# Group-normalised ReLU linear attention with position term, output projection and residual

A Trainium2 kernel in raw Bass, and a series of changes to it. Each change is traced through the code, then its result is given.

The kernel goes through 16 batches of 256 channels by 6400 tokens, in twelve blocks of 512 tokens and one of 256. The sync engine moves data with DMAs; ScalarE normalises and applies ReLU, the vector engine forms statistics, low parts and residuals, GpSimd forms further low parts, key sums and scaled queries, and TensorE transposes and multiplies into the eight banks of `banks8`. The stages are skewed: a block's query is taken two steps after its keys, and most of a batch's outputs are formed while the next batch runs, with a separate ending for the last batch. Ring buffers hold `q`, `hl`, `xn`, `zb`, `posb` and `xr`, and counting semaphores such as `u_ready`, `uh_ready` and `ul_ready`, with each engine's instruction order, order every write against the reads before and after it.

## The inputs

The reference program's inputs, by name, type and shape:

~~~text
x: float32 [16, 256, 80, 80]
L0_conv_qkv_w: float32 [768, 256]
L0_conv_qkv_b: float32 [768]
L0_conv_pos_enc: float32 [1, 6400, 256]
L0_conv_proj_w: float32 [256, 256]
L0_conv_proj_b: float32 [256]
~~~

## The kernel

This version passes the check below. Parts that the changes do not touch are left out, as marked.

~~~python
from contextlib import ExitStack
import numpy as np
import concourse.bass as bass
from concourse import mybir
B, C, H, W = 16, 256, 80, 80
N = H * W
HEADS = 8
HD = C // HEADS
P = 128
CC = C // P
GROUP = C // 32
BLK = 512
HALF = BLK // 2
TILES = HALF // P
NBLK = 1 + N // BLK
LAST = NBLK - 1
NHB = N // HALF
HPC = P // HD
GRP1 = 16
QSLOTS = 13
WIN = 12
GN_EPS = 1e-5
Z_EPS = 1e-6
def build(nc, x, wqk_d, wv_d, pw_d, bq_d, bk_d, bv_d, pb_d, pos, ident_d, gavg_d, hmask_d, bmask_d, esel_d, posb_d, y):
    F32 = mybir.dt.float32
    F32R = mybir.dt.float32r
    ALU = mybir.AluOpType
    ACT = mybir.ActivationFunctionType
    AX = mybir.AxisListType
    ctx = ExitStack()
    with ctx:
        def sb(name, shape, dt=F32):
            return ctx.enter_context(nc.sbuf_tensor(name, shape, dt))
        def ps(name, shape):
            return ctx.enter_context(nc.psum_tensor(name, shape, F32))
        def sem(name):
            return ctx.enter_context(nc.semaphore(name))
# ... lines 38 to 79 left out
        grs = sb("grs", [P, CC])
        rstd = sb("rstd", [P, CC])
        nbias = sb("nbias", [P, CC])
        banks8 = ps("banks8", [P, 8, BLK])
        psG = banks8[:, 0:2, :]
        psX = banks8[:, 2:5, :]
        psT = banks8[:, 5, :]
        psK = banks8[:, 6:8, :]
        pairs = (psK, banks8[:, 4:6, :])
        zd = nc.dram_tensor("z_rows", (2, P, BLK), F32, kind="Internal").ap()
        g_loaded = sem("g_loaded")
        w_loaded = sem("w_loaded")
        late_loaded = sem("late_loaded")
        x_last = [sem(f"x_last{i}") for i in range(8)]
        y_last = [sem(f"y_last{i}") for i in range(8)]
        z_last = [sem(f"z_last{i}") for i in range(5)]
        x_first = [sem(f"x_first{i}") for i in range(4)]
        xs_landed = [sem(f"xs_landed{i}") for i in range(3)]
        xa_landed = [sem(f"xa_landed{i}") for i in range(3)]
        xr_landed = [sem(f"xr_landed{i}") for i in range(4)]
        y_stored = [sem(f"y_stored{i}") for i in range(4)]
        pos_landed = [sem(f"pos_landed{i}") for i in range(3)]
        pos_stored = [sem(f"pos_stored{i}") for i in range(3)]
        pos_added = sem("pos_added")
        w_high = sem("w_high")
        w_low = sem("w_low")
        bvm_ready = sem("bvm_ready")
        bpb_done = sem("bpb_done")
        setup_done = sem("setup_done")
        first_stats = sem("first_stats")
        stats_done = sem("stats_done")
# ... lines 111 to 160 left out
        def size(t):
            return HALF if t == LAST else BLK
        def tokens(t):
            return bass.ds(t * BLK, size(t))
        def x_part(b, t):
            return x[b, :, :, tokens(t)].rearrange("c p n -> p c n")
        def halves(t):
            return (2 * t,) if t == LAST else (2 * t, 2 * t + 1)
        def tail_or(tail, ring, t, slots):
            return tail if t == LAST else ring[:, t % slots]
        def xs_of(t):
            return tail_or(xs_tail[:], xs, t, 2)
        def xa_of(t):
            return tail_or(xa_tail[:], xa, t, 2)
        def xr_of(t):
            return tail_or(xr_tail[:], xr, t, 3)
        def last_of(t):
            if t == LAST:
                return xs_tail[:]
            return (xs[:, 0], xs[:, 1], xa[:, 0], xa[:, 1], xr[:, 0], xr[:, 1], xr[:, 2])[t % 7]
        def last_slot(t):
            return 7 if t == LAST else t % 7
        def last_no(t):
            return 16 if t == LAST else 16 * (t // 7 + 1)
        def res_of(n, t):
            return last_of(t) if n == B - 1 else xr_of(t)
        def hl_of(t):
            return tail_or(hl_tail[:], hl, t, 4)
        def q_of(n, t):
            if (n, t) == (B - 1, LAST - 1):
                return posb[:, 0:CC]
            return q_tail[:, n % 2] if t == LAST else q[:, ((NBLK - 1) * n + t) % QSLOTS]
        def q_gone(n, t):
            return (n - 2, LAST) if t == LAST else divmod((NBLK - 1) * n + t - QSLOTS, NBLK - 1)
        def xn_of(n, t):
            return xn[:, (NBLK * n + t) % 2, :, 0:size(t)]
        def par(n, h):
            return (NHB * n + h) % 2
        def zb_of(n, t):
            return zb[:, (NBLK * n + t) % 2, :, 0:size(t)]
        def half_no(n, h):
            return NHB * n + h + 1
        def blk_no(n, t):
            return NBLK * n + t + 1
        def two_no(n, t, m):
            return CC * (NBLK * n + t) + m + 1
        def landed2(n, t):
            return 16 * (n + 1) if t == LAST else 16 * ((NBLK - 1) // 2 * n + t // 2 + 1)
        def landed3(n, t):
            return 16 * (n + 1) if t == LAST else 16 * ((NBLK - 1) // 3 * n + t // 3 + 1)
        def pos_slot(n, h):
            return (NHB * n + h) % 3
        def pos_no(n, h):
            return 16 * ((NHB * n + h) // 3 + 1)
        def zb_no(n, t):
            return 16 * HPC * ((NBLK * n + t) // 2 + 1)
        def slot2(t):
            return 2 if t == LAST else t % 2
        def slot3(t):
            return 3 if t == LAST else t % 3
        def wait(eng, s, v):
            if v > 0:
                eng.wait_ge(s, v)
        def first(n):
            return n == 0
        def has_out(n, t):
            return n > 1 or (n == 1 and t >= 3)
        def has_u(n, t):
            return n > 1 or (n == 1 and t >= 2)
        def has_zb(n, t):
            return n > 1 or (n == 1 and t >= 1)
        def back(n, t, k):
            return (n - 1, t - k) if t >= k else (n - 2, t + NBLK - k)
        def out_of(n, t):
            return back(n, t, 3)
        def u_of(n, t):
            return back(n, t, 2)
        def zb_at(n, t):
            return back(n, t, 1)
        def q_at(n, t):
            return (n, t - 2) if t >= 2 else (n - 1, t + NBLK - 2)
        def has_q(n, t):
            return n > 0 or t >= 2
        def stats_at(n, t):
            if first(n):
                plan = ((0, 1), (2, 3), (4, 5), (6,), (7,), (8,), (9,), (10,), (11, 12))
            else:
                plan = ((5,), (), (6,), (), (7,), (8,), (9,), (10, 11), (12,))
            ahead = ((0,), (1, 2), (3,), (4,))
            found = [(n + 1, s) for s in plan[t]] if t < 9 else [(n + 2, s) for s in ahead[t - 9]]
            return [(sn, s) for sn, s in found if sn < B]
        block = ctx.enter_context(nc.Block())
        @block.sync
        def _(sp):
# ... lines 255 to 257 left out
            def load_xa(n, t):
                sp.dma_start(xa_of(t), x_part(n, t)).then_inc(xa_landed[slot2(t)], 16)
            def load_xs(n, t):
                sp.dma_start(xs_of(t), x_part(n, t)).then_inc(xs_landed[slot2(t)], 16)
            def load_last(t):
                s = last_slot(t)
                if t in (4, 5, 6):
                    sp.wait_ge(y_stored[t - 4], landed3(B - 2, t + 5))
                elif 7 <= t < LAST:
                    sp.wait_ge(y_last[s], last_no(t) - 16)
                sp.dma_start(last_of(t), x_part(B - 1, t)).then_inc(x_last[s], 16)
            def store_last(t):
                sp.wait_ge(out_ready, two_no(B - 1, t, CC - 1))
                sp.dma_start(y[B - 1, :, :, tokens(t)].rearrange("c p n -> p c n"), last_of(t)).then_inc(y_last[last_slot(t)], 16)
            def load_xr(n, t):
                if t == LAST:
                    wait(sp, y_stored[3], 16 * n)
                else:
                    wait(sp, y_stored[t % 3], landed3(n, t) - 16)
                sp.dma_start(xr_of(t), x_part(n, t)).then_inc(xr_landed[slot3(t)], 16)
            def store_y(n, t):
                wait(sp, out_ready, two_no(n, t, CC - 1))
                sp.dma_start(y[n, :, :, tokens(t)].rearrange("c p n -> p c n"), xr_of(t)).then_inc(y_stored[slot3(t)], 16)
            def load_pos(n, h):
                if n == 1:
                    sp.wait_ge(pos_stored[h % 3], pos_no(0, h))
                src = pos if first(n) else posb_d
                sp.dma_start(posb[:, pos_slot(n, h), :], src[h, :, :]).then_inc(pos_landed[pos_slot(n, h)], 16)
# ... lines 286 to 298 left out
            def store_z(n, g):
                if n > 0:
                    t = 7 if g == 0 else LAST
                    sp.wait_ge(zb_landed[(NBLK * (n - 1) + t) % 2], zb_no(n - 1, t))
                sp.wait_ge(rc_ready, 4 * n + 2 * g + 2)
                sp.dma_start(zd[g], zt[:, g, :]).then_inc(z_stored[g], 16)
            def z_rows(t):
                r = 32 * (t % 4) + 8 * (t % 8 // 4)
                return zd[t // 8, r:r + 8, 0:size(t)].rearrange("(c h) n -> h c n", c=CC)
            def load_zb(n, t):
                wait(sp, u_ready, blk_no(n, t) - 2)
                sp.wait_ge(z_stored[t // 8], 16 * (n + 1))
                for h in range(HPC):
                    sp.dma_start(zb_of(n, t)[32 * h:32 * h + 32], z_rows(t)[h].partition_broadcast(HD)).then_inc(
                        zb_landed[(NBLK * n + t) % 2], 16)
            def load_z_last(t):
                if t == 0:
                    sp.wait_ge(t_done, half_no(B - 1, 2 * LAST))
                    sp.wait_ge(xl_ready, half_no(B - 1, 2 * LAST))
                elif t == 2:
                    sp.wait_ge(ks_done, NHB * B)
                elif t == 3:
                    sp.wait_ge(u_ready, blk_no(B - 2, LAST))
                elif t >= 5:
                    sp.wait_ge(u_ready, blk_no(B - 1, t - 5))
                sp.wait_ge(z_stored[t // 8], 16 * B)
                for h in range(HPC):
                    sp.dma_start(z_places[t % 5][32 * h:32 * h + 32, :, 0:size(t)], z_rows(t)[h].partition_broadcast(HD)).then_inc(
                        z_last[t % 5], 16)
            def next_xs(n, s):
                wait(sp, stats_done, blk_no(n - 1, s))
                if s < LAST - 2:
                    load_xs(n, s + 2)
                elif s < LAST and n + 1 < B:
                    load_xs(n + 1, s + 2 - LAST)
            def next_xa(n, t):
                wait(sp, xn_ready, blk_no(n, t))
                if t < LAST - 2:
                    load_xa(n, t + 2)
                elif t < LAST and n + 1 < B:
                    load_xa(n + 1, t + 2 - LAST)
            def step(n, t):
                if has_zb(n, t):
                    load_xr(*zb_at(n, t))
                next_pos(n, 2 * t)
                if t != 1 and has_zb(n, t):
                    load_zb(*zb_at(n, t))
                for sn, s in stats_at(n, t):
                    next_xs(sn, s)
                if t == 5 and n + 1 < B:
                    wait(sp, stats_done, NBLK * n)
                    load_xs(n + 1, LAST)
                if n == B - 1 and t == 1:
                    sp.wait_ge(stats_done, NBLK * (B - 1))
                    for i in (0, 1, LAST):
                        load_last(i)
                if first(n) and t == 3:
                    load_xa(1, 0)
                    load_xa(1, 1)
                if t == 8 and not first(n):
                    wait(sp, xn_ready, NBLK * n)
                    load_xa(n, LAST)
                if not first(n) and t < LAST:
                    next_xa(n, t + 1)
                elif n + 1 < B and t == LAST:
                    next_xa(n + 1, 0)
                if t < LAST:
                    next_pos(n, 2 * t + 1)
                if has_out(n, t) and (n, t) != (B - 1, LAST):
                    store_y(*out_of(n, t))
                if t == 1 and not first(n):
                    store_z(n - 1, 0)
                    load_zb(n - 1, 0)
                if t == 5 and not first(n):
                    store_z(n - 1, 1)
            def batch(n):
                for t in range(NBLK):
                    step(n, t)
            for t in range(NBLK):
                if t >= 4:
                    sp.wait_ge(x_first[t % 4], 16 * (t // 4))
                sp.dma_start(q_of(0, t), x_part(0, t)).then_inc(x_first[t % 4], 16)
                if t == 3:
                    sp.dma_start(gavg[:], gavg_d).then_inc(g_loaded, 16)
# ... lines 383 to 391 left out
                load_xs(1, t)
            for n in range(B):
                if n == 1:
                    sp.wait_ge(setup_done, 1)
                    sp.wait_ge(w_low, 1)
                batch(n)
            load_xr(B - 2, LAST)
            load_zb(B - 2, LAST)
            for t in (2, 3):
                sp.wait_ge(xn_ready, blk_no(B - 1, t + 8))
                load_last(t)
            store_z(B - 1, 0)
            for t in range(5):
                load_z_last(t)
            store_y(B - 2, LAST - 3)
            store_y(B - 2, LAST - 2)
            store_z(B - 1, 1)
            load_last(4)
            load_last(5)
            store_y(B - 2, LAST - 1)
            load_z_last(5)
            load_last(6)
            store_y(B - 2, LAST)
            load_z_last(6)
            for t in range(NBLK):
                if t + 7 < NBLK:
                    load_z_last(t + 7)
                store_last(t)
                if 7 <= t + 5 < LAST:
                    load_last(t + 5)
            for s in range(3):
                sp.wait_ge(y_stored[s], 16 * (NBLK - 1) // 3 * (B - 1))
            sp.wait_ge(y_stored[3], 16 * (B - 1))
            for t in range(5, NBLK):
                sp.wait_ge(y_last[last_slot(t)], last_no(t))
        @block.tensor
        def _(pe):
            mm = nc.tensor.matmul
            def gn_group_mean(n):
                pe.wait_ge(g_loaded, 16)
                if n == 1:
                    pe.wait_ge(setup_done, 1)
                pe.wait_ge(gn_step, 10 * n + 1)
                mm(psX[:, 1, 0:CC], gavg[:], mv[:, :, 0], start=True, stop=True).then_inc(gn_mean, 1)
            def gn_group_var(n):
                pe.wait_ge(gn_step, 10 * n + 4)
                mm(psX[:, 1, 0:CC], gavg[:], gvar[:], start=True, stop=True).then_inc(gn_var, 1)
            def transpose_and_k(n, h):
                t, tok = h // 2, h % 2 * HALF
                pe.wait_ge(xh_ready, blk_no(n, t))
                wait(pe, xtl_ready, half_no(n, h) - 1)
                for i in range(TILES):
# ... lines 444 to 469 left out
            def query(n, t, m, bank):
                query_to(n, t, m, psX[:, bank, 0:size(t)])
# ... lines 472 to 492 left out
            def output(n, t, u, banks, bank_free):
                k = size(t)
                mw = mhl_last if n == B - 1 else mhl
                pe.wait_ge(ul_ready, blk_no(n, t))
                if t == 0:
                    pe.wait_ge(ml_ready, n + 1)
# ... lines 499 to 521 left out
            def m_product(n, bank):
                pe.wait_ge(kvm_ready, n + 1)
                for c in range(CC):
                    last = mm(bank[:, c * C:(c + 1) * C], kvm[:, c, :], pw[:, c, :], start=True, stop=True)
                last.then_inc(m_done, 1)
# ... lines 527 to 557 left out
            def step(n, t):
                transpose_and_k(n, 2 * t)
                if t:
                    gram(n, 2 * t - 1)
                elif not first(n):
                    gram(n - 1, NHB - 1)
                if (n, t) == (B - 1, LAST):
                    return
                if has_q(n, t):
                    query_a(n, t)
                if has_out(n, t):
                    out_step(n, t, uhl)
                if t < LAST:
                    transpose_and_k(n, 2 * t + 1)
                    if t == 0 and not first(n):
                        wait(pe, out_ready, two_no(n - 2, LAST - 2, CC - 1))
                        key_sums(n - 1, psX[:, 1])
                    gram(n, 2 * t)
                if has_q(n, t):
                    query_b(n, t)
                if t == 0 and not first(n):
                    kv_product(n - 1, psX[:, 1])
                    pe.wait_ge(q_saved, two_no(*q_at(n, t), 0))
                    denominators(n - 1, 0, psX[:, 2])
                if t == 1 and not first(n):
                    wait(pe, out_ready, two_no(n - 2, LAST - 1, CC - 1))
                    m_product(n - 1, psX[:, 1])
                if t == 2 and not first(n):
                    pe.wait_ge(q_saved, two_no(*q_at(n, t), 0))
                    denominators(n - 1, 1, psX[:, 2])
                if first(n) and t == 6:
                    bias_product()
                if t in (9, 10) and n + 1 < B:
                    if not first(n):
                        on, ot = out_of(n, t)
                        pe.wait_ge(out_ready, two_no(on, ot, CC - 1))
                    if t == 9:
                        gn_group_mean(n + 1)
                    else:
                        gn_group_var(n + 1)
            def batch(n):
                for t in range(NBLK):
                    step(n, t)
            def bias_product():
                pe.wait_ge(bvm_ready, 1)
                for c in range(CC):
                    last = mm(psX[:, 1, c * C:(c + 1) * C], bvm[:, c, :], pw[:, c, :], start=True, stop=True)
                last.then_inc(bpb_done, 1)
            def finish(n):
                q2, q1, q0 = LAST - 2, LAST - 1, LAST
                def free(s, v):
                    return lambda: pe.wait_ge(s, v)
                def out_left(t, u, free0, free1):
                    output(n - 2, t, u, psX[:, 0:2], lambda m: (free0, free1)[m]())
# ... lines 612 to 649 left out
        def _(dve):
# ... lines 651 to 658 left out
            def gn_offsets(n):
# ... lines 660 to 663 left out
                dve.wait_ge(gn_step, 10 * n + 2)
                v.tensor_tensor(gtmp[:], gdev[:], gdev[:], ALU.mult).then_inc(gn_step, 1)
                dve.wait_ge(gn_step, 10 * n + 3)
                v.tensor_tensor(gvar[:], gtmp[:], mv[:, :, 1], ALU.add).then_inc(gn_step, 1)
            def gn_variance(n):
                dve.wait_ge(gn_var, n + 1)
                v.tensor_scalar(gvar[:], psX[:, 1, 0:CC], GN_EPS, None, ALU.add).then_inc(gn_step, 1)
            def gn_rstd(n):
                dve.wait_ge(gn_sqrt, n + 1)
                v.reciprocal(grs[:], gtmp[:]).then_inc(gn_step, 1)
                dve.wait_ge(gn_step, 10 * n + 6)
                v.tensor_tensor(gdev[:], grs[:], grs[:], ALU.mult).then_inc(gn_step, 1)
                dve.wait_ge(gn_step, 10 * n + 7)
                v.tensor_tensor(gdev[:], gdev[:], gvar[:], ALU.mult).then_inc(gn_step, 1)
                dve.wait_ge(gn_step, 10 * n + 8)
                v.tensor_scalar(gdev[:], gdev[:], -0.5, 1.5, ALU.mult, ALU.add).then_inc(gn_step, 1)
                dve.wait_ge(gn_step, 10 * n + 9)
                wait(dve, xn_ready, NBLK * n)
                v.tensor_tensor(rstd[:], grs[:], gdev[:], ALU.mult).then_inc(gn_step, 1)
                dve.wait_ge(gn_step, 10 * n + 10)
                v.scalar_tensor_tensor(out=nbias[:], in0=gmean[:], scalar=-1.0, in1=rstd[:],
                                       op0=ALU.mult, op1=ALU.mult).then_inc(gn_ready, 1)
            def block_stats(n, t):
                if t == 0:
                    dve.wait_ge(gn_step, 10 * (n - 1) + 1)
                dve.wait_ge(xs_landed[slot2(t)], landed2(n - 1, t))
                for c in range(CC):
                    last = v.bn_stats(stats[:, c, t, :], xs_of(t)[:, c, :])
                last.then_inc(stats_done, 1)
            def x_low_t(n, h):
                hp = par(n, h)
                dve.wait_ge(xth_ready, half_no(n, h))
                v.tensor_tensor(xt[:, hp, 1, :, :].rearrange("p i n -> p (i n)"), psT,
                                xt[:, hp, 0, :, :].rearrange("p i n -> p (i n)"), ALU.subtract).then_inc(xtl_ready, 1)
            def key_add(n, h):
                s = pos_slot(n, h)
                if first(n):
                    dve.wait_ge(pos_added, h + 1)
                else:
                    dve.wait_ge(pos_landed[s], pos_no(n, h))
                dve.wait_ge(k_done, half_no(n, h))
                v.tensor_tensor(psK[:, par(n, h), :], psK[:, par(n, h), :], posb[:, s, :], ALU.add).then_inc(kt_ready, 1)
            def key_low(n, h):
                hp = par(n, h)
                dve.wait_ge(kh_ready, half_no(n, h))
                v.scalar_tensor_tensor(out=kk[:, hp, :, 1, :], in0=psK[:, hp, :].rearrange("p (i n) -> p i n", i=TILES),
                                       scalar=0.0, in1=kk[:, hp, :, 0, :].bitcast(F32),
                                       op0=ALU.max, op1=ALU.subtract).then_inc(kl_ready, 1)
            def residual(n, t, banks):
                k = size(t)
                if n == B - 1:
                    dve.wait_ge(x_last[last_slot(t)], last_no(t))
                else:
                    dve.wait_ge(xr_landed[slot3(t)], landed3(n, t))
                for m in range(CC):
                    dve.wait_ge(o_done, two_no(n, t, CC - 1 if t == LAST else m))
                    src = banks[:, 0, m * HALF:m * HALF + k] if t == LAST else banks[:, m, 0:k]
                    xs_ = res_of(n, t)[:, m, :]
                    v.scalar_tensor_tensor(out=xs_, in0=src, scalar=pb[:, m:m + 1], in1=xs_,
                                           op0=ALU.add, op1=ALU.add).then_inc(out_ready, 1)
            def g_total(n):
                dve.wait_ge(gl_copied, n + 1)
                v.tensor_tensor(mt[:], psG[:, :, 0:C], mt[:], ALU.add).then_inc(gt_ready, 1)
            def key_scale(n, bank):
                dve.wait_ge(ksum_done, n + 1)
                v.tensor_tensor(swin[:, :, WIN:WIN + HPC], hmask[:].unsqueeze(1).broadcast_to([P, CC, HPC]),
                                bank[:, 0:CC].unsqueeze(2).broadcast_to([P, CC, HPC]),
                                ALU.mult).then_inc(swin_ready, 1)
                v.tensor_copy(ksc[:], bank[:, 0:CC]).then_inc(ksc_ready, 1)
            def kv_masked(n, bank):
                dve.wait_ge(kv_done, n + 1)
                kvt = bank[:, 0:CC * P].rearrange("p (c n) -> p c n", c=CC)
                for h in range(HPC):
                    d = slice(h * HD, (h + 1) * HD)
                    last = v.tensor_copy(kvm[d, :, d], kvt[d, :, d])
                last.then_inc(kvm_ready, 1)
            def m_total(n, bank):
                dve.wait_ge(m_done, n + 1)
                for c in range(CC):
                    last = v.scalar_tensor_tensor(out=mt[:, c, :], in0=bpb[:, c, :], scalar=ksc[:, c:c + 1],
                                                  in1=bank[:, c * C:(c + 1) * C], op0=ALU.mult, op1=ALU.add)
                last.then_inc(m_sum, 1)
            def m_low(n):
                dve.wait_ge(mh_ready, n + 1)
                mw = mhl_last if n == B - 1 else mhl
                v.tensor_tensor(mw[:, 1, :, :], mt[:], mw[:, 0, :, :], ALU.subtract).then_inc(ml_ready, 1)
            def invert(n, g, parts=(0, 1)):
                dve.wait_ge(zt_ready, 2 * n + g + 1)
                for i in parts:
                    v.reciprocal(zt[:, g, i * HALF:(i + 1) * HALF], zt[:, g, i * HALF:(i + 1) * HALF]).then_inc(rc_ready, 1)
            def step(n, t):
                junction = not first(n)
                if t == 1 and junction:
                    kv_masked(n - 1, psX[:, 1])
                x_low_t(n, 2 * t)
                key_add(n, 2 * t)
                if t == 1 and junction:
                    invert(n - 1, 0)
                if t == 2 and junction:
                    m_total(n - 1, psX[:, 1])
                for sn, s in stats_at(n, t):
                    block_stats(sn, s)
                key_low(n, 2 * t)
                if t == 0 and junction:
                    g_total(n - 1)
                if has_out(n, t) and (n, t) != (B - 1, LAST):
                    on, ot = out_of(n, t)
                    residual(on, ot, psX[:, 0:2])
                if t in (3, 4) and junction:
                    invert(n - 1, 1, (t - 3,))
                if t < LAST:
                    x_low_t(n, 2 * t + 1)
                    key_add(n, 2 * t + 1)
                    if t == 0 and junction:
                        key_scale(n - 1, psX[:, 1])
                    if t == 2 and junction:
                        m_low(n - 1)
                    key_low(n, 2 * t + 1)
                if n + 1 < B:
                    if t == 8:
                        gn_channels(n + 1)
                    if t == 9:
                        gn_offsets(n + 1)
                    if t == 10:
                        gn_variance(n + 1)
                    if t == 11:
                        gn_rstd(n + 1)
                if first(n):
                    late_setup(t)
            def late_setup(t):
                if t == 2:
                    dve.wait_ge(late_loaded, 16 * 6)
                if t == 5:
                    for c in range(CC):
                        last = v.tensor_scalar(bvm[:, c, :], bmask, bv[:, c:c + 1], None, ALU.mult)
                    last.then_inc(bvm_ready, 1)
                if t == 7:
                    dve.wait_ge(bpb_done, 1)
                    v.tensor_copy(bpb[:].rearrange("p c n -> p (c n)"), psX[:, 1, :]).then_inc(setup_done, 1)
            def batch(n):
                for t in range(NBLK):
                    step(n, t)
            def u_low(n, t):
                dve.wait_ge(uh_ready, blk_no(n, t))
                u = u_last_of[t % 7]
                v.tensor_tensor(u[:, 1, :, 0:size(t)], pairs[t % 2][:, :, 0:size(t)], u[:, 0, :, 0:size(t)],
                                ALU.subtract).then_inc(ul_ready, 1)
            def finish(n):
                key_scale(n - 1, psT)
                g_total(n - 1)
                invert(n - 1, 0)
                residual(n - 2, LAST - 3, psX[:, 0:2])
                kv_masked(n - 1, psT)
                invert(n - 1, 1)
                residual(n - 2, LAST - 2, psX[:, 0:2])
                m_total(n - 1, psT)
                m_low(n - 1)
                residual(n - 2, LAST - 1, psX[:, 0:2])
                u_low(n - 1, 0)
                residual(n - 2, LAST, psX[:, 0:2])
                u_low(n - 1, 1)
                for t in range(NBLK):
                    if t + 2 < NBLK:
                        u_low(n - 1, t + 2)
                    residual(n - 1, t, psX[:, 0:2] if t % 2 else psG)
            v.memset(ones, 1.0)
            v.memset(zeps, Z_EPS)
            v.memset(kvm[:], 0.0)
            v.memset(swin[:], 0.0)
            def first_x(t):
                dve.wait_ge(x_first[t % 4], 16 * (t // 4 + 1))
                for c in range(CC):
                    last = v.bn_stats(stats[:, c, t, :], q_of(0, t)[:, c, :])
                last.then_inc(first_stats, 1)
            for t in range(NBLK):
# ... lines 839 to 847 left out
        def _(act):
            a = nc.scalar.activation
            def gn_root(n):
                act.wait_ge(gn_step, 10 * n + 5)
                a(gtmp[:], gvar[:], ACT.Sqrt).then_inc(gn_sqrt, 1)
            def normalise(n, t):
                src = q_of(0, t) if first(n) else xa_of(t)
                if not first(n):
                    act.wait_ge(xa_landed[slot2(t)], landed2(n - 1, t))
                act.wait_ge(gn_ready, n + 1)
                used = NHB * n + (2 * t - 2 if t else -1)
                wait(act, t_done, used)
                wait(act, xl_ready, used)
                for c in range(CC):
                    last = a(xn_of(n, t)[:, c, :], src[:, c, :], ACT.Identity,
                             bias=nbias[:, c:c + 1], scale=rstd[:, c:c + 1])
                last.then_inc(xn_ready, 1)
            def xn_high(n, t):
                if t == LAST:
                    wait(act, q_done, two_no(n - 1, LAST, 1))
                elif t >= 4:
                    act.wait_ge(q_done, two_no(n, t - 4, 1))
                else:
                    wait(act, q_done, two_no(n - 1, t + 8, 1))
                act.wait_ge(xn_ready, blk_no(n, t))
                a(hl_of(t)[:, 0, :, :], xn_of(n, t), ACT.Copy).then_inc(xh_ready, 1)
            def x_high_t(n, h):
                act.wait_ge(t_done, half_no(n, h))
                wait(act, g_done, half_no(n, h) - 2)
                a(xt[:, par(n, h), 0, :, :].rearrange("p i n -> p (i n)"), psT, ACT.Copy).then_inc(xth_ready, 1)
            def key_high(n, h):
                wait(act, g_done, half_no(n, h) - 2)
                act.wait_ge(kt_ready, half_no(n, h))
                a(kk[:, par(n, h), :, 0, :], psK[:, par(n, h), :].rearrange("p (i n) -> p i n", i=TILES),
                  ACT.Relu).then_inc(kh_ready, 1)
            def key_keep(n, h):
                wait(act, ks_done, half_no(n, h) - 2)
                act.wait_ge(kl_ready, half_no(n, h))
                a(kt[:, par(n, h), :], psK[:, par(n, h), :], ACT.Relu).then_inc(kr_ready, 1)
            def save_q(n, t, m, bank):
                save_from(n, t, m, psX[:, bank, 0:size(t)])
            def save_from(n, t, m, src):
                if m == 0:
                    if (n, t) == (B - 1, LAST - 1):
                        act.wait_ge(kt_ready, NHB * B)
                    else:
                        wait(act, ul_ready, blk_no(*q_gone(n, t)))
                act.wait_ge(q_done, two_no(n, t, m))
                a(q_of(n, t)[:, m, :], src, ACT.Relu, bias=bq[:, m:m + 1]).then_inc(q_saved, 1)
            def u_high(n, t, u, used):
                act.wait_ge(u_ready, blk_no(n, t))
                wait(act, o_done, used)
                a(u[:, 0, :, 0:size(t)], q_of(n, t), ACT.Copy).then_inc(uh_ready, 1)
            def u_step(n, t):
                un, ut = u_of(n, t)
                u_high(un, ut, uhl, two_no(un, ut, 1) - CC)
            def g_copy(n):
                act.wait_ge(g_done, NHB * (n + 1))
                wait(act, ml_ready, n)
                if first(n):
                    act.wait_ge(pos_added, NHB)
                a(mt[:], psG[:, :, C:2 * C], ACT.Copy).then_inc(gl_copied, 1)
            def z_plus(n, g, bank):
                act.wait_ge(den_done, 2 * n + g + 1)
                wait(act, z_stored[g], 16 * n)
                a(zt[:, g, :], bank, ACT.Identity, bias=zeps).then_inc(zt_ready, 1)
            def m_high(n):
                act.wait_ge(m_sum, n + 1)
                wait(act, o_done, CC * NBLK * n)
                a(mhl[:, 0, :, :], mt[:], ACT.Copy).then_inc(mh_ready, 1)
            def m_high_last():
                act.wait_ge(m_sum, B)
                act.wait_ge(q_done, two_no(B - 1, LAST, 1))
                a(mhl_last[:, 0, :, :], mt[:], ACT.Copy).then_inc(mh_ready, 1)
            def first_step(t):
                x_high_t(0, 2 * t)
                key_high(0, 2 * t)
                normalise(0, t + 1)
                x_high_t(0, 2 * t + 1)
                key_keep(0, 2 * t)
                xn_high(0, t + 1)
                if has_q(0, t):
                    save_q(*q_at(0, t), 0, 2)
                key_high(0, 2 * t + 1)
                key_keep(0, 2 * t + 1)
                if has_q(0, t):
                    save_q(*q_at(0, t), 1, 0)
                if t == 10:
                    gn_root(1)
            def step(n, t):
                if first(n) and t < LAST:
                    first_step(t)
                    return
                if t in (1, 3) and not first(n):
                    z_plus(n - 1, t // 2, psX[:, 2])
                x_high_t(n, 2 * t)
                if t == 0 and not first(n):
                    g_copy(n - 1)
                if t == LAST and n + 1 < B:
                    normalise(n + 1, 0)
                    xn_high(n + 1, 0)
                key_high(n, 2 * t)
                if has_q(n, t):
                    save_q(*q_at(n, t), 0, 2)
                key_keep(n, 2 * t)
                if (n, t) == (B - 1, LAST):
                    return
                if t < LAST:
                    normalise(n, t + 1)
                    xn_high(n, t + 1)
                if t == 2 and not first(n):
                    m_high(n - 1)
                if t < LAST:
                    x_high_t(n, 2 * t + 1)
                    key_high(n, 2 * t + 1)
                    key_keep(n, 2 * t + 1)
                if has_q(n, t):
                    save_q(*q_at(n, t), 1, 0)
                if has_u(n, t):
                    u_step(n, t)
                if t == 10 and n + 1 < B:
                    gn_root(n + 1)
            def batch(n):
                for t in range(NBLK):
                    step(n, t)
            def finish(n):
                q2, q1, q0 = LAST - 2, LAST - 1, LAST
                def u_left(t, u, s, v):
                    act.wait_ge(s, v)
                    act.wait_ge(u_ready, blk_no(n - 2, t))
                    a(u[:, 0, :, 0:size(t)], q_of(n - 2, t), ACT.Copy).then_inc(uh_ready, 1)
                def u_last(t):
                    act.wait_ge(u_ready, blk_no(n - 1, t))
                    if t == 0:
                        act.wait_ge(zt_ready, 2 * n)
# ... lines 983 to 985 left out
                    else:
                        act.wait_ge(ul_ready, blk_no(n - 1, t - 2))
                    a(pairs[t % 2][:, :, 0:size(t)], q_of(n - 1, t), ACT.Copy)
                    if t == 0:
                        act.wait_ge(q_done, two_no(n - 1, q2, 1))
# ... lines 991 to 996 left out
                    else:
                        act.wait_ge(o_done, two_no(n - 1, t - 7, 1))
                    a(u_last_of[t % 7][:, 0, :, 0:size(t)], q_of(n - 1, t), ACT.Copy).then_inc(uh_ready, 1)
                g_copy(n - 1)
                save_q(n - 1, q2, 1, 0)
                save_q(n - 1, q1, 0, 2)
                z_plus(n - 1, 0, psK[:, 0, :])
                save_from(n - 1, q1, 1, psK[:, 1, :])
# ... lines 1005 to 1016 left out
            a(wqk[:, 0, :, :], wqk_raw, ACT.Copy).then_inc(w_high, 1)
            normalise(0, 0)
            xn_high(0, 0)
            for n in range(B):
                batch(n)
            finish(B)
        @block.gpsimd
        def _(pool):
            g = nc.gpsimd
            def xn_low(n, t):
                pool.wait_ge(xh_ready, blk_no(n, t))
                for h in halves(t):
                    s = slice(h % 2 * HALF, h % 2 * HALF + HALF)
                    g.tensor_tensor(hl_of(t)[:, 1, :, s], xn_of(n, t)[:, :, s], hl_of(t)[:, 0, :, s],
                                    ALU.subtract).then_inc(xl_ready, 1)
            def key_sum(n, h):
                if h == 0:
                    return
                both = kacc[:].rearrange("p i n -> p (i n)")
                pool.wait_ge(kr_ready, half_no(n, h))
                if h == 1:
                    wait(pool, ksum_done, n)
                    g.tensor_tensor(both, kt[:, 0, :], kt[:, 1, :], ALU.add).then_inc(ks_done, 2)
                else:
                    wait(pool, ks_done, half_no(n, h) - 1)
                    g.tensor_tensor(both, both, kt[:, par(n, h), :], ALU.add).then_inc(ks_done, 1)
            def pos_add(h):
                s = pos_slot(0, h)
                both = posb[:, s, :].rearrange("p (i n) -> p i n", i=TILES)
                pool.wait_ge(pos_landed[s], pos_no(0, h))
                g.tensor_tensor(both, both, bk_b[:], ALU.add).then_inc(pos_added, 1)
            def scale_last(t):
                pool.wait_ge(z_last[t % 5], 16 * HPC * (t // 5 + 1))
                g.tensor_tensor(q_of(B - 1, t), q_of(B - 1, t), z_places[t % 5][:, :, 0:size(t)], ALU.mult).then_inc(u_ready, 1)
            def scale(n, t):
                pool.wait_ge(zb_landed[(NBLK * n + t) % 2], zb_no(n, t))
                g.tensor_tensor(q_of(n, t), q_of(n, t), zb_of(n, t), ALU.mult).then_inc(u_ready, 1)
            def u_low(n, t, u):
                pool.wait_ge(uh_ready, blk_no(n, t))
                g.tensor_tensor(u[:, 1, :, 0:size(t)], q_of(n, t), u[:, 0, :, 0:size(t)], ALU.subtract).then_inc(ul_ready, 1)
            def step(n, t):
                if first(n) and t < LAST:
                    pos_add(2 * t + 2)
                    xn_low(0, t + 1)
                    key_sum(0, 2 * t)
                    if t < LAST - 1:
                        pos_add(2 * t + 3)
                    key_sum(0, 2 * t + 1)
                    return
                if has_out(n, t):
                    u_low(*out_of(n, t), uhl)
                key_sum(n, 2 * t)
                if t < LAST:
                    xn_low(n, t + 1)
                elif n + 1 < B:
                    xn_low(n + 1, 0)
                if has_u(n, t):
                    scale(*u_of(n, t))
                if t < LAST:
                    key_sum(n, 2 * t + 1)
            def batch(n):
                for t in range(NBLK):
                    step(n, t)
            pool.wait_ge(w_high, 1)
            g.tensor_tensor(wqk[:, 1, :, :], wqk_raw, wqk[:, 0, :, :], ALU.subtract).then_inc(w_low, 1)
            pos_add(0)
            xn_low(0, 0)
            pos_add(1)
            for n in range(B):
                batch(n)
            for t in (LAST - 1, LAST):
                scale(B - 2, t)
            for t, u in ((LAST - 2, hl[:, 0]), (LAST - 1, hl[:, 1]), (LAST, uhl)):
                u_low(B - 2, t, u)
            for t in range(NBLK):
                scale_last(t)
def kernel(**inputs):
# ... lines 1094 to 1124 left out
    args = [nc.dram_tensor(name, a.shape, f32, kind="ExternalInput").ap() for name, a in arrays.items()]
    posb = nc.dram_tensor("pos_plus_bk", (NHB, P, TILES * C), f32, kind="Internal").ap()
    y = nc.dram_tensor("y", (B, CC, P, N), f32, kind="ExternalOutput").ap()
# ... lines 1128 to 1131 left out
~~~

## The check

Each version is built for the chip and then run in the instruction-level simulator with its race detector on. The run must end, and the outputs must be finite and agree with the reference within bounds. A version can fail by a data race (a PSUM bank conflict among them), a semaphore race, a deadlock, NaN or inf, wrong values, a read of memory that it has not written, or a refusal by the build. The simulator fills memory that was never written with NaN and refuses most reads of bytes that still belong to an earlier tile.

## Change 1, to the kernel above

This one passes the check and is taken as given; some later changes start from it.

~~~diff
--- before.py
+++ after.py
@@ -709,6 +709,9 @@
                 v.scalar_tensor_tensor(out=kk[:, hp, :, 1, :], in0=psK[:, hp, :].rearrange("p (i n) -> p i n", i=TILES),
                                        scalar=0.0, in1=kk[:, hp, :, 0, :].bitcast(F32),
                                        op0=ALU.max, op1=ALU.subtract).then_inc(kl_ready, 1)
+            def scale(n, t):
+                dve.wait_ge(zb_landed[(NBLK * n + t) % 2], zb_no(n, t))
+                v.tensor_tensor(q_of(n, t), q_of(n, t), zb_of(n, t), ALU.mult).then_inc(u_ready, 1)
             def residual(n, t, banks):
                 k = size(t)
                 if n == B - 1:
~~~

## Change 2, on top of change 1

~~~diff
--- before.py
+++ after.py
@@ -404,19 +404,21 @@
             for t in range(5):
                 load_z_last(t)
             store_y(B - 2, LAST - 3)
+            load_last(4)
             store_y(B - 2, LAST - 2)
             store_z(B - 1, 1)
-            load_last(4)
+            load_z_last(5)
+            store_y(B - 2, LAST - 1)
             load_last(5)
-            store_y(B - 2, LAST - 1)
-            load_z_last(5)
+            load_z_last(6)
+            store_y(B - 2, LAST)
+            load_z_last(7)
             load_last(6)
-            store_y(B - 2, LAST)
-            load_z_last(6)
+            load_z_last(8)
             for t in range(NBLK):
-                if t + 7 < NBLK:
-                    load_z_last(t + 7)
                 store_last(t)
+                if t + 9 < NBLK:
+                    load_z_last(t + 9)
                 if 7 <= t + 5 < LAST:
                     load_last(t + 5)
             for s in range(3):
@@ -780,6 +782,7 @@
                     if t == 0 and junction:
                         key_scale(n - 1, psX[:, 1])
                     if t == 2 and junction:
+                        scale(*u_of(n, t))
                         m_low(n - 1)
                     key_low(n, 2 * t + 1)
                 if n + 1 < B:
@@ -817,9 +820,10 @@
                 invert(n - 1, 0)
                 residual(n - 2, LAST - 3, psX[:, 0:2])
                 kv_masked(n - 1, psT)
-                invert(n - 1, 1)
+                invert(n - 1, 1, (0,))
                 residual(n - 2, LAST - 2, psX[:, 0:2])
                 m_total(n - 1, psT)
+                invert(n - 1, 1, (1,))
                 m_low(n - 1)
                 residual(n - 2, LAST - 1, psX[:, 0:2])
                 u_low(n - 1, 0)
@@ -962,12 +966,13 @@
                     m_high(n - 1)
                 if t < LAST:
                     x_high_t(n, 2 * t + 1)
+                if has_u(n, t):
+                    u_step(n, t)
+                if t < LAST:
                     key_high(n, 2 * t + 1)
                     key_keep(n, 2 * t + 1)
                 if has_q(n, t):
                     save_q(*q_at(n, t), 1, 0)
-                if has_u(n, t):
-                    u_step(n, t)
                 if t == 10 and n + 1 < B:
                     gn_root(n + 1)
             def batch(n):
@@ -1053,6 +1058,7 @@
                 g.tensor_tensor(q_of(B - 1, t), q_of(B - 1, t), z_places[t % 5][:, :, 0:size(t)], ALU.mult).then_inc(u_ready, 1)
             def scale(n, t):
                 pool.wait_ge(zb_landed[(NBLK * n + t) % 2], zb_no(n, t))
+                pool.wait_ge(u_ready, blk_no(n, t) - 1)
                 g.tensor_tensor(q_of(n, t), q_of(n, t), zb_of(n, t), ALU.mult).then_inc(u_ready, 1)
             def u_low(n, t, u):
                 pool.wait_ge(uh_ready, blk_no(n, t))
@@ -1066,15 +1072,15 @@
                         pos_add(2 * t + 3)
                     key_sum(0, 2 * t + 1)
                     return
-                if has_out(n, t):
-                    u_low(*out_of(n, t), uhl)
                 key_sum(n, 2 * t)
+                if (n, t) == (B - 1, LAST):
+                    return
                 if t < LAST:
                     xn_low(n, t + 1)
                 elif n + 1 < B:
                     xn_low(n + 1, 0)
                 if has_u(n, t):
-                    scale(*u_of(n, t))
+                    u_low(*u_of(n, t), uhl)
                 if t < LAST:
                     key_sum(n, 2 * t + 1)
             def batch(n):
~~~

The change reorders the sync engine's final loads, calls the vector `scale` at `t == 2`, splits an `invert`, and moves `u_step` and GpSimd's `u_low` earlier, the latter replacing `scale` there. Two things are to be checked: whether every block gets one `scale`, so that `u_ready` reaches each awaited count, and whether each `load_z_last` wait is met without a DMA queued behind it.

The vector `scale` is called in one place, under `if t == 2 and junction`, where `u_of(n, 2)` is block (n - 1, 0). GpSimd's step now calls `u_low` in its place; `scale(B - 2, t)` and `scale_last` follow all batches. Batch 1 therefore gives `u_ready` one increment, for block (0, 0).

In step (1, 3) ScalarE's `u_step` takes block (0, 1) and waits for `blk_no(0, 1)` = 2. The next vector `scale` stands in step (2, 2), behind `key_low(1, 7)`, which waits for `kh_ready` 33. That count comes from `key_high(1, 7)`, which ScalarE issues after the waiting `u_step`. GpSimd stops too: `u_low(0, 1)` needs `uh_ready` 2 from the same `u_step`.

The `load_z_last` calls stand behind `batch(n)` on the sync engine. In step (1, 4) that engine calls `load_zb(0, 3)`, whose `wait(sp, u_ready, blk_no(n, t) - 2)` also asks for 2, so none of them is reached. ScalarE waits for the vector engine and the vector engine for ScalarE: a deadlock.

Verdict: it deadlocks.

Result: the version deadlocked.

~~~text
DeadlockException: Deadlock detected!
simulate(): machine quiescent with 36 timeline(s) still parked — deadlock:
  core 0 I-23387: parked on SemWait { wait: SyncWait { sync_type: semaphore, id: 173, ant_name: Some("kh_ready"), wait_mode: sem_ge_imm, wait_value: Some(33), wait_reg: None }, receive_overhead_ns: 7 }
  core 0 I-23389: parked on DeviceAcquire { device: Engine { engine: DVE, component: WAIT_STAGE }, role: OTHER, parts: DeviceParts { mask: 65535, mode: 0 } }
  core 0 I-23391: parked on DeviceAcquire { device: Engine { engine: DVE, component: WAIT_STAGE }, role: OTHER, parts: DeviceParts { mask: 65535, mode: 0 } }
  core 0 I-28812: parked on SemWait { wait: SyncWait { sync_type: semaphore, id: 194, ant_name: Some("u_ready"), wait_mode: sem_ge_imm, wait_value: Some(2), wait_reg: None }, receive_overhead_ns: 4 }
[cut]
~~~

## Change 3, on top of change 1

~~~diff
--- before.py
+++ after.py
@@ -404,19 +404,21 @@
             for t in range(5):
                 load_z_last(t)
             store_y(B - 2, LAST - 3)
+            load_last(4)
             store_y(B - 2, LAST - 2)
             store_z(B - 1, 1)
-            load_last(4)
+            load_z_last(5)
+            store_y(B - 2, LAST - 1)
             load_last(5)
-            store_y(B - 2, LAST - 1)
-            load_z_last(5)
+            load_z_last(6)
+            store_y(B - 2, LAST)
+            load_z_last(7)
             load_last(6)
-            store_y(B - 2, LAST)
-            load_z_last(6)
+            load_z_last(8)
             for t in range(NBLK):
-                if t + 7 < NBLK:
-                    load_z_last(t + 7)
                 store_last(t)
+                if t + 9 < NBLK:
+                    load_z_last(t + 9)
                 if 7 <= t + 5 < LAST:
                     load_last(t + 5)
             for s in range(3):
~~~

The change reorders the sync engine's final DMAs, issuing `load_last(4)` and `load_z_last(5)` onward earlier, and `load_last(5)` and `load_last(6)` later. Two things are to be checked: whether each `load_last` overwrites an `xr` slot only after its `store_y` has completed, and whether the `u_ready` waits in `load_z_last` are met without any DMA queued behind them.

`last_of` puts blocks 4, 5 and 6 into `xr[:, 0]`, `xr[:, 1]` and `xr[:, 2]`, and `load_last` first awaits `landed3(B - 2, t + 5)` = 16 * (56 + 3 + 1) = 960 on `y_stored[t - 4]`. Each slot is stored four times a batch over 15 batches, 60 stores of 16, the last being block 9, 10 or 11 of batch 14. Each of those `store_y` calls stands ahead of its `load_last`. The Trainium skill's page "DMA: Bandwidth & Descriptors" says only the full 16 means landed, so 960 means all 60.

From block 5 on, `load_z_last(t)` awaits `scale_last(t - 5)`, whose data `load_z_last(t - 5)` brings, earlier on this queue. Ahead of `scale_last(0)` GpSimd needs `uh_ready` 195. Loads behind `load_z_last(5)` feed `scale_last(6)` onward and `residual` of block 5 onward, which follows `u_low(n - 1, 7)` and its `uh_ready` 203; count 195 cannot need them. In the loop `store_last(t)` needs at most `scale_last(t + 2)`, and the `load_z_last` calls through block t + 8 are issued by then, as is `load_last(t)`.

Verdict: it passes the check.

Result: the version passed the check.

## Change 4, on top of change 3

~~~diff
--- before.py
+++ after.py
@@ -769,6 +769,8 @@
                 for sn, s in stats_at(n, t):
                     block_stats(sn, s)
                 key_low(n, 2 * t)
+                if has_u(n, t) and t != 2:
+                    scale(*u_of(n, t))
                 if t == 0 and junction:
                     g_total(n - 1)
                 if has_out(n, t) and (n, t) != (B - 1, LAST):
@@ -782,6 +784,7 @@
                     if t == 0 and junction:
                         key_scale(n - 1, psX[:, 1])
                     if t == 2 and junction:
+                        scale(*u_of(n, t))
                         m_low(n - 1)
                     key_low(n, 2 * t + 1)
                 if n + 1 < B:
@@ -819,9 +822,10 @@
                 invert(n - 1, 0)
                 residual(n - 2, LAST - 3, psX[:, 0:2])
                 kv_masked(n - 1, psT)
-                invert(n - 1, 1)
+                invert(n - 1, 1, (0,))
                 residual(n - 2, LAST - 2, psX[:, 0:2])
                 m_total(n - 1, psT)
+                invert(n - 1, 1, (1,))
                 m_low(n - 1)
                 residual(n - 2, LAST - 1, psX[:, 0:2])
                 u_low(n - 1, 0)
@@ -964,12 +968,13 @@
                     m_high(n - 1)
                 if t < LAST:
                     x_high_t(n, 2 * t + 1)
+                if has_u(n, t):
+                    u_step(n, t)
+                if t < LAST:
                     key_high(n, 2 * t + 1)
                     key_keep(n, 2 * t + 1)
                 if has_q(n, t):
                     save_q(*q_at(n, t), 1, 0)
-                if has_u(n, t):
-                    u_step(n, t)
                 if t == 10 and n + 1 < B:
                     gn_root(n + 1)
             def batch(n):
@@ -1055,6 +1060,7 @@
                 g.tensor_tensor(q_of(B - 1, t), q_of(B - 1, t), z_places[t % 5][:, :, 0:size(t)], ALU.mult).then_inc(u_ready, 1)
             def scale(n, t):
                 pool.wait_ge(zb_landed[(NBLK * n + t) % 2], zb_no(n, t))
+                pool.wait_ge(u_ready, blk_no(n, t) - 1)
                 g.tensor_tensor(q_of(n, t), q_of(n, t), zb_of(n, t), ALU.mult).then_inc(u_ready, 1)
             def u_low(n, t, u):
                 pool.wait_ge(uh_ready, blk_no(n, t))
@@ -1068,15 +1074,15 @@
                         pos_add(2 * t + 3)
                     key_sum(0, 2 * t + 1)
                     return
-                if has_out(n, t):
-                    u_low(*out_of(n, t), uhl)
                 key_sum(n, 2 * t)
+                if (n, t) == (B - 1, LAST):
+                    return
                 if t < LAST:
                     xn_low(n, t + 1)
                 elif n + 1 < B:
                     xn_low(n + 1, 0)
                 if has_u(n, t):
-                    scale(*u_of(n, t))
+                    u_low(*u_of(n, t), uhl)
                 if t < LAST:
                     key_sum(n, 2 * t + 1)
             def batch(n):
~~~

The change moves `scale` in the batch steps from GpSimd to the vector engine, issues `u_step` and `u_low` earlier, and splits one `invert`. Two things are to be checked: whether `u_ready`, now incremented by two engines, counts each block once and in order, and whether the earlier `u_step` waits only on vector and tensor work that can finish without later ScalarE instructions.

`has_u` holds from step (1, 2) to (15, 12), 11 + 14 * 13 = 193 steps, and the vector `scale` runs once in each, on blocks (0, 0) to (14, 10) in order. The Trainium skill's page "PSUM — Partial Sum Buffer" calls VectorE's queue strict FIFO, so count k means block k is scaled. GpSimd keeps (14, 11) and (14, 12), and its new `pool.wait_ge(u_ready, blk_no(n, t) - 1)` asks for 193 and 194, so the two engines' increments do not mix.

`u_step` awaits `u_ready` of its block and `o_done` of the block before. For t other than 2, `scale` follows `key_low(n, 2 * t)`, whose `kh_ready` comes from `key_high(n, 2 * t)`, ahead of `u_step`. At t = 2 it follows `key_add(n, 5)` and precedes `key_low(n, 5)`; `x_low_t(n, 5)` needs `x_high_t(n, 5)`, also ahead. `o_done` comes from `out_step`, before `transpose_and_k(n, 2 * t + 1)`, and its `ul_ready` from GpSimd's preceding step. Neither chain holds `key_high(n, 2 * t + 1)`, `key_keep(n, 2 * t + 1)` or the second `save_q`, now behind `u_step`.

Verdict: it passes the check.

Result: the version passed the check.
